# A change to a kernel

A Trainium2 kernel in Tile for eight cores. Each change is traced through the code before it is run; then its result is given, and at the end why.

## The inputs

The reference program's inputs, by name, type and shape, before any split over the cores:

~~~text
x: bfloat16 [16, 256, 28, 28]
L0_conv_centroids1: bfloat16 [256, 16, 9]
L0_conv_wsub1: bfloat16 [256, 9, 256]
L0_conv_bn1_gamma: bfloat16 [256]
L0_conv_bn1_beta: bfloat16 [256]
L0_conv_bn1_mean: bfloat16 [256]
L0_conv_bn1_var: bfloat16 [256]
L0_conv_centroids2: bfloat16 [256, 16, 9]
L0_conv_wsub2: bfloat16 [256, 9, 256]
L0_conv_bn2_gamma: bfloat16 [256]
L0_conv_bn2_beta: bfloat16 [256]
L0_conv_bn2_mean: bfloat16 [256]
L0_conv_bn2_var: bfloat16 [256]
L0_conv_se_w1: bfloat16 [256, 16]
L0_conv_se_b1: bfloat16 [16]
L0_conv_se_w2: bfloat16 [16, 256]
L0_conv_se_b2: bfloat16 [256]
~~~

## The kernel

This version passes the check below.

~~~python
import numpy as np
import ml_dtypes
import concourse.bass as bass
import concourse.tile as tile
from concourse import mybir
from concourse.kernels.custom_comms.mesh import tile_mesh_allgather_device
BF = mybir.dt.bfloat16
F32 = mybir.dt.float32
ALU = mybir.AluOpType
ACTF = mybir.ActivationFunctionType
AX = mybir.AxisListType
ET = mybir.EngineType
PSUM = bass.MemoryType.PSUM
DRAM = bass.MemoryType.DRAM
PADN = 904
UNITS = [(0, 16), (16, 12)]
def input_shard_spec():
    return {"x": (("core_a", "core_b", "hbm"), None, None, None)}
def _consts():
    p = np.arange(128)
    c = {}
    c["ident"] = np.eye(128)
    tmpl = np.zeros((128, 128))
    for g in range(4):
        for u in range(2):
            own = (p // 32 == g) & ((p // 16) % 2 == u)
            tmpl[own, 32 * g + 16 * u + 11] = -1.0
    c["tmpl"] = tmpl
    sel = np.zeros((128, 4, 32))
    for q in range(4):
        for pp in range(128):
            sel[pp, q, 8 * q + pp // 16] = 1.0
    c["sel"] = sel.reshape(128, 128)
    bf = np.concatenate([c["ident"], c["tmpl"], c["sel"]], axis=1).astype(ml_dtypes.bfloat16)
    f = np.zeros((128, 144), np.float32)
    f[:, 0:128] = (p[:, None] // 8 == p[None, :] // 8) / 8.0
    for j in range(8):
        f[:, 128 + j] = 2.0 * (p // 16 == j)
    f[:, 140] = np.where(p % 16 == 11, 0.0, 1.0)
    return bf, f
def kernel(tc, ins, outs):
    nc = tc.nc
    bfc_np, fc_np = _consts()
    bfc_d = nc.inline_tensor(bfc_np, name="bfc")
    fc_d = nc.inline_tensor(fc_np, name="fc")
    ones_d = nc.inline_tensor(np.ones((8, 16 * 480), ml_dtypes.bfloat16), name="onesrow")
    x = ins["x"]
    out = outs[0]
    I = lambda k: ins["L0_conv_" + k]
    from contextlib import ExitStack
    with ExitStack() as st:
        st.enter_context(nc.allow_low_precision(reason="bf16 tiles"))
        st.enter_context(nc.allow_non_contiguous_dma(reason="small parameter vectors"))
        cp = st.enter_context(tc.tile_pool(name="cp", bufs=1))
        wk = st.enter_context(tc.tile_pool(name="wk", bufs=2))
        dr = st.enter_context(tc.tile_pool(name="dr", bufs=1, space=DRAM))
        ps = st.enter_context(tc.tile_pool(name="ps", bufs=1, space=PSUM))
        nc.scalar.preload_act_table_set("natural_log_exp_and_others")
        bfc = cp.tile([128, 384], BF, name="bfc_s")
        fc = cp.tile([128, 144], F32, name="fc_s")
        nc.sync.dma_start(out=bfc[:], in_=bfc_d[:, :])
        nc.sync.dma_start(out=fc[:], in_=fc_d[:, :])
        ident = bfc[:, 0:128]
        tmpl = bfc[:, 128:256]
        xs = cp.tile([128, 2, 2, 784], BF, name="xs")
        for im in range(2):
            nc.sync.dma_start(out=xs[:, im], in_=x[im].rearrange("(h p) a b -> p h (a b)", p=128))
        par = cp.tile([128, 10, 2], BF, name="par")
        names = ["bn1_gamma", "bn1_beta", "bn1_mean", "bn1_var", "bn2_gamma", "bn2_beta", "bn2_mean", "bn2_var", "se_b2"]
        for j, nm in enumerate(names):
            nc.gpsimd.dma_start(out=par[:, j, :], in_=I(nm).rearrange("(h p) -> p h", p=128))
        w1 = cp.tile([128, 2, 16], BF, name="w1")
        nc.gpsimd.dma_start(out=w1[:], in_=I("se_w1").rearrange("(h p) r -> p h r", p=128))
        w2 = cp.tile([16, 256], BF, name="w2")
        nc.gpsimd.dma_start(out=w2[:], in_=I("se_w2")[:, :])
        b1 = cp.tile([16, 1], BF, name="b1")
        nc.gpsimd.dma_start(out=b1[:], in_=I("se_b1").rearrange("(p o) -> p o", o=1))
        NP = 4
        Pt = [cp.tile([128, 16, 480], BF, name=f"P{i}") for i in range(NP)]
        for i in range(NP):
            nc.gpsimd.memset(Pt[i][:].bitcast(F32), 0.0)
            for j in range(2):
                nc.gpsimd.dma_start(out=Pt[i][9 + j::16].rearrange("p t n -> p (t n)"), in_=ones_d[0:8, :])
        pad = cp.tile([128, 2, 2, PADN], BF, name="pad")
        nc.vector.memset(pad[:].bitcast(F32), 0.0)
        mT = [cp.tile([128, 480], BF, name=f"mT{i}") for i in range(2)]
        for i in range(2):
            nc.gpsimd.memset(mT[i][:], 0.0)
        pad_d = [dr.tile([2, 256, PADN], BF, name=f"pad_d{i}") for i in range(2)]
        stats = cp.tile([128, 4, 2, 6], F32, name="stats")
        mv = cp.tile([128, 4, 2], F32, name="mv")
        xf = xs[:].rearrange("p i h n -> p (i h) n")
        for j in range(4):
            for k in range(2):
                nc.vector.bn_stats(stats[:, j, k, :], xf[:, j, k * 392:(k + 1) * 392])
            nc.vector.bn_aggr(mv[:, j, :], stats[:, j, :, :])
        sq = cp.tile([128, 4], F32, name="sq")
        nc.vector.tensor_tensor(sq[:], mv[:, :, 0], mv[:, :, 0], op=ALU.mult)
        nc.vector.tensor_tensor(mv[:, :, 1], mv[:, :, 1], sq[:], op=ALU.add)
        gps = ps.tile([128, 4, 2], F32, name="gps", tag="acc0")
        nc.tensor.matmul(gps[:].rearrange("p a b -> p (a b)"), fc[:, 0:128], mv[:].rearrange("p a b -> p (a b)"), start=True, stop=True)
        gmv = cp.tile([128, 4, 2], F32, name="gmv")
        nc.vector.tensor_copy(gmv[:], gps[:])
        grs = cp.tile([128, 4], F32, name="grs")
        gnb = cp.tile([128, 4], F32, name="gnb")
        nc.vector.tensor_tensor(sq[:], gmv[:, :, 0], gmv[:, :, 0], op=ALU.mult)
        nc.vector.tensor_tensor(grs[:], gmv[:, :, 1], sq[:], op=ALU.subtract)
        nc.vector.tensor_scalar(grs[:], grs[:], 0.0, 1e-5, op0=ALU.max, op1=ALU.add)
        nc.scalar.activation(grs[:], grs[:], ACTF.Ln)
        nc.scalar.activation(grs[:], grs[:], ACTF.Exp, scale=-0.5)
        nc.vector.scalar_tensor_tensor(gnb[:], gmv[:, :, 0], -1.0, grs[:], op0=ALU.mult, op1=ALU.mult)
        def pad_in(dst, im, h):
            return pad[:, im, h, 0:900].rearrange("p (r c) -> p r c", c=30)[:, 1:29, 1:29]
        for im in range(2):
            for h in range(2):
                j = im * 2 + h
                nc.vector.tensor_scalar(pad_in(pad, im, h), xs[:, im, h].rearrange("p (r c) -> p r c", c=28),
                                        grs[:, j:j + 1], gnb[:, j:j + 1], op0=ALU.mult, op1=ALU.add)
            nc.sync.dma_start(out=pad_d[0][im].rearrange("(h p) n -> p h n", p=128), in_=pad[:, im])
        inv = cp.tile([128, 2, 2], F32, name="inv")
        shf = cp.tile([128, 2, 2], F32, name="shf")
        for cv in range(2):
            nc.vector.tensor_scalar(inv[:, cv, :], par[:, 4 * cv + 3, :], 1e-5, None, op0=ALU.add)
            nc.scalar.activation(inv[:, cv, :], inv[:, cv, :], ACTF.Ln)
            nc.scalar.activation(inv[:, cv, :], inv[:, cv, :], ACTF.Exp, scale=-0.5)
            nc.vector.tensor_tensor(inv[:, cv, :], inv[:, cv, :], par[:, 4 * cv, :], op=ALU.mult)
            nc.vector.tensor_tensor(shf[:, cv, :], inv[:, cv, :], par[:, 4 * cv + 2, :], op=ALU.mult)
            nc.vector.tensor_tensor(shf[:, cv, :], par[:, 4 * cv + 1, :], shf[:, cv, :], op=ALU.subtract)
        AT = [cp.tile([128, 32, 32], BF, name=f"AT{i}") for i in range(2)]
        BT = [None, None]
        lut = [cp.tile([128, 32, 256], BF, name=f"lut{i}") for i in range(2)]
        def prep(cv):
            BT[cv] = wk.tile([128, 32, 128], BF, name="BT", tag="BT", bufs=1)
            cn = wk.tile([128, 32, 9], BF, name="cn", tag="cn")
            nc.sync.dma_start(out=cn[:], in_=I(f"centroids{cv + 1}").rearrange("(t c) k s -> (c k) t s", c=8))
            T = wk.tile([128, 32, 128], BF, name="T", tag="e", bufs=3)
            nc.vector.tensor_copy(T[:], tmpl.unsqueeze(1).to_broadcast([128, 32, 128]))
            for j in range(8):
                nc.vector.tensor_scalar(T[:, :, 16 * j:16 * j + 9], cn[:], fc[:, 128 + j:129 + j], None, op0=ALU.mult)
            c2 = wk.tile([128, 32, 9], F32, name="c2", tag="c2", bufs=1)
            nc.vector.tensor_tensor(c2[:], cn[:], cn[:], op=ALU.mult)
            nsq = wk.tile([128, 32], F32, name="nsq", tag="nsq")
            nc.vector.tensor_reduce(nsq[:], c2[:], axis=AX.X, op=ALU.add)
            hi = wk.tile([128, 32], BF, name="hi", tag="hi")
            lo = wk.tile([128, 32], F32, name="lo", tag="lo")
            nc.vector.tensor_scalar(hi[:], nsq[:], -1.0, None, op0=ALU.mult)
            nc.vector.scalar_tensor_tensor(lo[:], nsq[:], -1.0, hi[:], op0=ALU.mult, op1=ALU.subtract)
            for j in range(8):
                nc.vector.tensor_scalar(T[:, :, 16 * j + 9], hi[:], fc[:, 128 + j:129 + j], 0.5, op0=ALU.mult, op1=ALU.mult)
                nc.vector.tensor_scalar(T[:, :, 16 * j + 10], lo[:], fc[:, 128 + j:129 + j], 0.5, op0=ALU.mult, op1=ALU.mult)
            for b in range(4):
                tp = ps.tile([128, 8, 128], BF, name="tp", tag="bz")
                for k in range(8):
                    nc.tensor.transpose(tp[:, k, :], T[:, 8 * b + k, :], ident)
                nc.vector.tensor_scalar(BT[cv][:, 8 * b:8 * b + 8, :], tp[:], fc[:, 140:141], None, op0=ALU.mult)
                for g in range(4):
                    nc.scalar.copy(AT[cv][32 * g:32 * g + 32, 8 * b:8 * b + 8, :], tp[32 * g:32 * g + 32, :, 32 * g:32 * g + 32])
            for hh in range(2):
                wP = wk.tile([128, 16, 256], BF, name="wP", tag="e", bufs=3)
                nc.gpsimd.memset(wP[:].bitcast(F32), 0.0)
                wv = I(f"wsub{cv + 1}").rearrange("(t j) s o -> s j t o", j=8)
                for s in range(9):
                    nc.sync.dma_start(out=wP[s::16], in_=wv[s][:, 16 * hh:16 * hh + 16, :])
                for q in range(4):
                    lg = [ps.tile([128, 2, 512], F32, name=f"lg{k}", tag=f"lg{k}") for k in range(2)]
                    for i in range(4):
                        for g in range(4):
                            tl = 4 * q + i
                            nc.tensor.matmul(lg[g // 2][32 * i:32 * i + 32, g % 2, 0:256], AT[cv][32 * g:32 * g + 32, 16 * hh + tl, :],
                                             wP[32 * g:32 * g + 32, tl, :], start=True, stop=True, tile_position=(32 * g, 32 * i))
                    for k in range(2):
                        for g2 in range(2):
                            g = 2 * k + g2
                            dst = lut[cv][:, 16 * hh + 4 * g + q, :]
                            if g2 == 0:
                                nc.vector.tensor_scalar(dst, lg[k][:, g2, 0:256], 0.5, None, op0=ALU.mult)
                            else:
                                nc.scalar.mul(dst, lg[k][:, g2, 0:256], 0.5)
        prep(0)
        ybn = cp.tile([128, 2, 2, 784], BF, name="ybn")
        ysum = cp.tile([128, 2, 2, 2], F32, name="ysum")
        H = [(cv, im, U, h) for cv in range(2) for im in range(2) for U in range(2) for h in range(2)]
        NH = len(H)
        state = {}
        def load_patches(n):
            cv, im, U, h = H[n]
            r0, nr = UNITS[U]
            P = Pt[n % NP]
            pv = pad_d[cv][im].rearrange("(t j) n -> j t n", j=8)
            for s in range(9):
                off = (r0 + s // 3) * 30 + s % 3
                nc.sync.dma_start(out=P[s::16, :, 0:nr * 30], in_=pv[:, 16 * h:16 * h + 16, off:off + nr * 30])
        def stage_B(n):
            cv, im, U, h = H[n]
            r0, nr = UNITS[U]
            P = Pt[n % NP]
            mt = mT[n % 2]
            pieces = []
            for pt in range(nr // 4):
                m = wk.tile([128, 8, 16], BF, name="m", tag="m")
                def piece(tb, pt=pt, m=m):
                    B = ps.tile([128, 512], F32, name="B", tag="bz")
                    for k in range(4):
                        tl = 4 * tb + k
                        nc.tensor.matmul(B[0:120, 128 * k:128 * k + 128],
                                         P[:, tl, 120 * pt:120 * pt + 120],
                                         BT[cv][:, 16 * h + tl, :], start=True, stop=True)
                    nc.vector.tensor_reduce(m[0:120, :, 4 * tb:4 * tb + 4].rearrange("p j t -> p t j"),
                                            B[0:120].rearrange("p (t j k) -> p t j k", t=4, j=8), axis=AX.X, op=ALU.max)
                def fin(pt=pt, m=m):
                    mp = ps.tile([128, 120], BF, name="mp", tag="bz")
                    nc.tensor.transpose(mp[:], m[0:120].rearrange("p j t -> p (j t)"), ident[0:120, 0:120])
                    nc.scalar.copy(mt[:, 120 * pt:120 * pt + 120], mp[:])
                for tb in range(4):
                    pieces.append(lambda tb=tb, f=piece: f(tb))
                pieces.append(fin)
            def send():
                md_ = dr.tile([8, 16, 480], BF, name=f"md{n}")
                nc.gpsimd.dma_start(out=md_[:].rearrange("j t n -> (j t) n"), in_=mt[:])
                nc.gpsimd.dma_start(out=P[11::16].rearrange("p t n -> p (t n)"), in_=md_[:].rearrange("j t n -> j (t n)"))
            pieces.append(send)
            return pieces
        def stage_A(n, q):
            cv, im, U, h = H[n]
            r0, nr = UNITS[U]
            N = nr * 28
            P = Pt[n % NP]
            if q == 0:
                state[n] = dict(e=wk.tile([128, 16, 448], BF, name="e", tag="e", bufs=3))
            e = state[n]["e"]
            lg = [ps.tile([128, 2, 512], F32, name=f"lg{k}", tag=f"lg{k}") for k in range(2)]
            for i in range(4):
                for g in range(4):
                    tl = 4 * q + i
                    nc.tensor.matmul(lg[g // 2][32 * i:32 * i + 32, g % 2, 0:N], AT[cv][32 * g:32 * g + 32, 16 * h + tl, :],
                                     P[32 * g:32 * g + 32, tl, 0:nr * 30].rearrange("p (r c) -> p r c", c=30)[:, :, 0:28],
                                     start=True, stop=True, tile_position=(32 * g, 32 * i))
            ev = e[:].rearrange("p (g q) n -> p g q n", q=4)
            for k in range(2):
                nc.scalar.activation(ev[:, 2 * k:2 * k + 2, q, 0:N], lg[k][:, :, 0:N], ACTF.Exp)
        def stage_Z(n):
            cv, im, U, h = H[n]
            N = UNITS[U][1] * 28
            e = state[n]["e"]
            Z = ps.tile([128, 512], F32, name="Z", tag="Z")
            for q in range(4):
                for g in range(4):
                    nc.tensor.matmul(Z[32 * g:32 * g + 32, 0:N], bfc[:, 256 + 32 * q:288 + 32 * q], e[:, 4 * g + q, 0:N],
                                     start=(q == 0), stop=(q == 3), tile_position=(0, 32 * g))
            lz = wk.tile([128, 448], F32, name="lz", tag="lz")
            R = wk.tile([128, 448], BF, name="R", tag="R")
            nc.scalar.activation(lz[:, 0:N], Z[:, 0:N], ACTF.Ln)
            nc.scalar.activation(R[:, 0:N], lz[:, 0:N], ACTF.Exp, scale=-1.0)
            Rd = dr.tile([8, 16, N], BF, name=f"Rd{n}")
            nc.sync.dma_start(out=Rd[:].rearrange("i j n -> j i n"), in_=R[:, 0:N])
            for k in range(2):
                Rf = wk.tile([128, 8 * 448], BF, name="Rb", tag="Rb", bufs=3)
                Rb = Rf[:, 0:8 * N].rearrange("p (j n) -> p j n", n=N)
                nc.sync.dma_start(out=Rf[:, 0:8 * N], in_=Rd[:, 8 * k:8 * k + 8, :].rearrange("i j n -> i (j n)").unsqueeze(1).to_broadcast([8, 16, 8 * N]))
                for jj in range(0, 8, 4):
                    j0 = 8 * k + jj
                    nc.vector.tensor_tensor(e[:, j0:j0 + 4, 0:N], e[:, j0:j0 + 4, 0:N], Rb[:, jj:jj + 4, :], op=ALU.mult)
        acc = [None, None]
        def stage_main(n, g):
            cv, im, U, h = H[n]
            r0, nr = UNITS[U]
            N = nr * 28
            e = state[n]["e"]
            if h == 0 and g == 0:
                for o in range(2):
                    acc[o] = ps.tile([128, 512], F32, name=f"acc{o}", tag=f"acc{o}")
            for q in range(4):
                for o in range(2):
                    nc.tensor.matmul(acc[o][:, 0:N], lut[cv][:, 16 * h + 4 * g + q, 128 * o:128 * o + 128], e[:, 4 * g + q, 0:N],
                                     start=(h == 0 and g == 0 and q == 0), stop=(h == 1 and g == 3 and q == 3))
            if h == 1 and g == 3:
                for o in range(2):
                    if cv == 0:
                        dst = pad[:, im, o, 0:900].rearrange("p (r c) -> p r c", c=30)[:, 1 + r0:1 + r0 + nr, 1:29]
                        nc.scalar.activation(dst, acc[o][:, 0:N].rearrange("p (r c) -> p r c", c=28), ACTF.Relu,
                                             bias=shf[:, 0, o:o + 1], scale=inv[:, 0, o:o + 1])
                    else:
                        nc.scalar.activation(ybn[:, im, o, r0 * 28:r0 * 28 + N], acc[o][:, 0:N], ACTF.Identity,
                                             bias=shf[:, 1, o:o + 1], scale=inv[:, 1, o:o + 1],
                                             accum_out=ysum[:, im, o, U:U + 1])
                if cv == 0 and U == 1:
                    nc.sync.dma_start(out=pad_d[1][im].rearrange("(h p) n -> p h n", p=128), in_=pad[:, im])
        load_patches(0)
        load_patches(1)
        with tc.manual_schedule(engines={ET.PE}):
            for n in range(NH + 2):
                if n == 6:
                    prep(1)
                if n + 2 < NH:
                    load_patches(n + 2)
                bp = stage_B(n + 2) if n + 2 < NH and H[n + 2][0] == 1 else []
                nb = len(bp)
                for q in range(4):
                    if n < NH:
                        stage_A(n, q)
                    lo, hi = nb * q // 4, nb * (q + 1) // 4
                    mid = (lo + hi) // 2
                    for f in bp[lo:mid]:
                        f()
                    if n >= 2:
                        stage_main(n - 2, q)
                    for f in bp[mid:hi]:
                        f()
                if n < NH:
                    stage_Z(n)
        ym = cp.tile([128, 2, 2], F32, name="ym")
        nc.vector.tensor_reduce(ym[:], ysum[:], axis=AX.X, op=ALU.add)
        ymb = cp.tile([128, 2, 2], BF, name="ymb")
        nc.vector.tensor_scalar(ymb[:], ym[:], 1.0 / 784.0, None, op0=ALU.mult)
        s1 = ps.tile([16, 2], F32, name="s1", tag="Z")
        for o in range(2):
            nc.tensor.matmul(s1[:], w1[:, o, :], ymb[:, :, o], start=(o == 0), stop=(o == 1))
        r1 = cp.tile([16, 2], BF, name="r1")
        b1f = cp.tile([16, 1], F32, name="b1f")
        nc.vector.tensor_copy(b1f[:], b1[:])
        nc.vector.tensor_scalar(r1[:], s1[:], b1f[:, 0:1], 0.0, op0=ALU.add, op1=ALU.max)
        s2 = ps.tile([128, 2, 2], F32, name="s2", tag="bz")
        for o in range(2):
            nc.tensor.matmul(s2[:, o, :], w2[:, 128 * o:128 * o + 128], r1[:], start=True, stop=True)
        hb = cp.tile([128, 2], F32, name="hb")
        nc.vector.tensor_scalar(hb[:], par[:, 8, :], 0.5, None, op0=ALU.mult)
        sg = cp.tile([128, 2, 2], F32, name="sg")
        for o in range(2):
            nc.scalar.activation(sg[:, o, :], s2[:, o, :], ACTF.Tanh, bias=hb[:, o:o + 1], scale=0.5)
        nc.vector.tensor_scalar(sg[:], sg[:], 0.5, 0.5, op0=ALU.mult, op1=ALU.add)
        mine = cp.tile([128, 2, 2, 784], BF, name="mine")
        for im in range(2):
            for o in range(2):
                j = im * 2 + o
                gx = wk.tile([128, 784], F32, name="gx", tag="e", bufs=3)
                nc.vector.tensor_scalar(gx[:], xs[:, im, o], grs[:, j:j + 1], gnb[:, j:j + 1], op0=ALU.mult, op1=ALU.add)
                nc.vector.scalar_tensor_tensor(gx[:], ybn[:, im, o], sg[:, o, im:im + 1], gx[:], op0=ALU.mult, op1=ALU.add)
                nc.vector.scalar_tensor_tensor(mine[:, im, o], gx[:], 0.0, xs[:, im, o], op0=ALU.max, op1=ALU.add)
        md = dr.tile([128, 3136], BF, name="md")
        ed = dr.tile([8, 128, 3136], BF, name="ed")
        nc.sync.dma_start(out=md[:], in_=mine[:].rearrange("p i h n -> p (i h n)"))
        tile_mesh_allgather_device(tc, ed[:], md[:], replica_groups=[list(range(8))])
        ov = out.rearrange("(r i) (h p) a b -> r p (i h) (a b)", i=2, h=2)
        for r in range(8):
            nc.sync.dma_start(out=ov[r], in_=ed[r].rearrange("p (j n) -> p j n", n=784))
~~~

## The check

Each version is built for the chip and then run in the instruction-level simulator with its race detector on. The run must end, and the outputs must be finite and agree with the reference within bounds. A version can fail by a data race, a semaphore race, a deadlock, NaN or inf, wrong values, a read of memory that it has not written, or a refusal by the build. The simulator fills memory that was never written with NaN and refuses most reads of bytes that still belong to an earlier tile. Tile gives a tile its slot at its first write; tiles of one tag take their slots in the order in which the code first writes them, while other ready work may be reordered; a deadlock over slots is found when the kernel is built. The race detector takes semaphore waits and drains, with what follows from them, as order. Queue order serves between TensorE's matmuls and transposes, except in the row-tile case below; on another engine it does not order a compute instruction's write after an earlier compute instruction's read, whatever the distance. It also counts as data races, when nothing orders them, two engines on one PSUM bank and 32-partition quadrant, reads included; two matmuls from different row tiles of one tiling mode into one bank and quadrant; and two Pool instructions in which different Q7 cores both read or both write the same 16 partitions, the cores being counted from each operand's start partition. A wait on an engine's compute instruction covers its earlier compute instructions. Most reads of SBUF or PSUM bytes last written under another tensor's name are refused, padding included.

## Change 1, to the kernel above

~~~diff
--- before.py
+++ after.py
@@ -149,7 +149,7 @@
                 nc.vector.tensor_scalar(T[:, :, 16 * j + 9], hi[:], fc[:, 128 + j:129 + j], 0.5, op0=ALU.mult, op1=ALU.mult)
                 nc.vector.tensor_scalar(T[:, :, 16 * j + 10], lo[:], fc[:, 128 + j:129 + j], 0.5, op0=ALU.mult, op1=ALU.mult)
             for b in range(4):
-                tp = ps.tile([128, 8, 128], BF, name="tp", tag="bz")
+                tp = ps.tile([128, 8, 128], BF, name="tp", tag="bz", bufs=2)
                 for k in range(8):
                     nc.tensor.transpose(tp[:, k, :], T[:, 8 * b + k, :], ident)
                 nc.vector.tensor_scalar(BT[cv][:, 8 * b:8 * b + 8, :], tp[:], fc[:, 140:141], None, op0=ALU.mult)
@@ -199,7 +199,7 @@
             for pt in range(nr // 4):
                 m = wk.tile([128, 8, 16], BF, name="m", tag="m")
                 def piece(tb, pt=pt, m=m):
-                    B = ps.tile([128, 512], F32, name="B", tag="bz")
+                    B = ps.tile([128, 512], F32, name="B", tag="bz", bufs=2)
                     for k in range(4):
                         tl = 4 * tb + k
                         nc.tensor.matmul(B[0:120, 128 * k:128 * k + 128],
@@ -208,7 +208,7 @@
                     nc.vector.tensor_reduce(m[0:120, :, 4 * tb:4 * tb + 4].rearrange("p j t -> p t j"),
                                             B[0:120].rearrange("p (t j k) -> p t j k", t=4, j=8), axis=AX.X, op=ALU.max)
                 def fin(pt=pt, m=m):
-                    mp = ps.tile([128, 120], BF, name="mp", tag="bz")
+                    mp = ps.tile([128, 120], BF, name="mp", tag="bz", bufs=2)
                     nc.tensor.transpose(mp[:], m[0:120].rearrange("p j t -> p (j t)"), ident[0:120, 0:120])
                     nc.scalar.copy(mt[:, 120 * pt:120 * pt + 120], mp[:])
                 for tb in range(4):
@@ -242,7 +242,7 @@
             cv, im, U, h = H[n]
             N = UNITS[U][1] * 28
             e = state[n]["e"]
-            Z = ps.tile([128, 512], F32, name="Z", tag="Z")
+            Z = ps.tile([128, 512], F32, name="Z", tag="bz", bufs=2)
             for q in range(4):
                 for g in range(4):
                     nc.tensor.matmul(Z[32 * g:32 * g + 32, 0:N], bfc[:, 256 + 32 * q:288 + 32 * q], e[:, 4 * g + q, 0:N],
@@ -261,19 +261,18 @@
                     j0 = 8 * k + jj
                     nc.vector.tensor_tensor(e[:, j0:j0 + 4, 0:N], e[:, j0:j0 + 4, 0:N], Rb[:, jj:jj + 4, :], op=ALU.mult)
         acc = [None, None]
-        def stage_main(n, g):
+        def stage_main(n, g, q):
             cv, im, U, h = H[n]
             r0, nr = UNITS[U]
             N = nr * 28
             e = state[n]["e"]
-            if h == 0 and g == 0:
+            if h == 0 and g == 0 and q == 0:
                 for o in range(2):
                     acc[o] = ps.tile([128, 512], F32, name=f"acc{o}", tag=f"acc{o}")
-            for q in range(4):
-                for o in range(2):
-                    nc.tensor.matmul(acc[o][:, 0:N], lut[cv][:, 16 * h + 4 * g + q, 128 * o:128 * o + 128], e[:, 4 * g + q, 0:N],
-                                     start=(h == 0 and g == 0 and q == 0), stop=(h == 1 and g == 3 and q == 3))
-            if h == 1 and g == 3:
+            for o in range(2):
+                nc.tensor.matmul(acc[o][:, 0:N], lut[cv][:, 16 * h + 4 * g + q, 128 * o:128 * o + 128], e[:, 4 * g + q, 0:N],
+                                 start=(h == 0 and g == 0 and q == 0), stop=(h == 1 and g == 3 and q == 3))
+            if h == 1 and g == 3 and q == 3:
                 for o in range(2):
                     if cv == 0:
                         dst = pad[:, im, o, 0:900].rearrange("p (r c) -> p r c", c=30)[:, 1 + r0:1 + r0 + nr, 1:29]
@@ -285,41 +284,41 @@
                                              accum_out=ysum[:, im, o, U:U + 1])
                 if cv == 0 and U == 1:
                     nc.sync.dma_start(out=pad_d[1][im].rearrange("(h p) n -> p h n", p=128), in_=pad[:, im])
-        load_patches(0)
-        load_patches(1)
+        for n in range(3):
+            load_patches(n)
         with tc.manual_schedule(engines={ET.PE}):
             for n in range(NH + 2):
                 if n == 6:
                     prep(1)
-                if n + 2 < NH:
-                    load_patches(n + 2)
+                if n + 3 < NH:
+                    load_patches(n + 3)
                 bp = stage_B(n + 2) if n + 2 < NH and H[n + 2][0] == 1 else []
                 nb = len(bp)
+                done = 0
                 for q in range(4):
                     if n < NH:
                         stage_A(n, q)
-                    lo, hi = nb * q // 4, nb * (q + 1) // 4
-                    mid = (lo + hi) // 2
-                    for f in bp[lo:mid]:
-                        f()
-                    if n >= 2:
-                        stage_main(n - 2, q)
-                    for f in bp[mid:hi]:
-                        f()
+                    for k in range(4):
+                        if n >= 2:
+                            stage_main(n - 2, q, k)
+                        upto = nb * (4 * q + k + 1) // 16
+                        for f in bp[done:upto]:
+                            f()
+                        done = upto
                 if n < NH:
                     stage_Z(n)
         ym = cp.tile([128, 2, 2], F32, name="ym")
         nc.vector.tensor_reduce(ym[:], ysum[:], axis=AX.X, op=ALU.add)
         ymb = cp.tile([128, 2, 2], BF, name="ymb")
         nc.vector.tensor_scalar(ymb[:], ym[:], 1.0 / 784.0, None, op0=ALU.mult)
-        s1 = ps.tile([16, 2], F32, name="s1", tag="Z")
+        s1 = ps.tile([16, 2], F32, name="s1", tag="bz", bufs=2)
         for o in range(2):
             nc.tensor.matmul(s1[:], w1[:, o, :], ymb[:, :, o], start=(o == 0), stop=(o == 1))
         r1 = cp.tile([16, 2], BF, name="r1")
         b1f = cp.tile([16, 1], F32, name="b1f")
         nc.vector.tensor_copy(b1f[:], b1[:])
         nc.vector.tensor_scalar(r1[:], s1[:], b1f[:, 0:1], 0.0, op0=ALU.add, op1=ALU.max)
-        s2 = ps.tile([128, 2, 2], F32, name="s2", tag="bz")
+        s2 = ps.tile([128, 2, 2], F32, name="s2", tag="bz", bufs=2)
         for o in range(2):
             nc.tensor.matmul(s2[:, o, :], w2[:, 128 * o:128 * o + 128], r1[:], start=True, stop=True)
         hb = cp.tile([128, 2], F32, name="hb")
~~~

### Trace

1. The diff, hunk by hunk.
 - prep: `tp` (tag "bz") gains `bufs=2`.
 - stage_B `piece`: `B` gains `bufs=2`, tag "bz".
 - stage_B `fin`: `mp` gains `bufs=2`, tag "bz".
 - stage_Z: `Z` moves from tag "Z" to tag "bz", two slots.
 - stage_main: takes a third argument `q`; one call now issues two matmuls instead of eight. The acc0/acc1 allocation, start, stop and evacuation conditions carry `q`.
 - Loop: three patch loads up front instead of two, `load_patches(n + 3)` instead of `n + 2`, and pieces of stage_B spread over sixteen points. This touches `Pt`, `pad_d`, `mT`, `m`.
 - Tail: `s1` moves to tag "bz", and `s1` and `s2` carry `bufs=2`.

2. PSUM space. The Trainium skill gives eight 2 KiB banks per partition. `lg0` and `lg1` are [2, 512] F32, 4096 B, two banks each: 4. `acc0` and `acc1` take one each: 6 (`gps` shares acc0). Tag "bz" holds `tp` at 8 x 128 x 2 = 2048 B, `B` at 2048 B, `Z` at 2048 B and smaller ones: one bank per slot, two slots: 8. Tag "Z" has no user left, since both `Z` and `s1` moved. The total was 8 and is 8. It fits.

3. Rotation of "bz". Could the joint tag deadlock? Inside iteration n the PE order is fixed by `manual_schedule`: pieces B, `mp`, then `Z` at the end. Each `B` is released by its `tensor_reduce`, each `mp` by `nc.scalar.copy`, each `Z` by the `ACTF.Ln` activation. Those readers depend on matmuls or transposes already issued into that tile. `fin` transposes `m`, produced by the reduces of four earlier pieces, and the reduces need no further "bz" slot. In the tail `s1` is read by the `r1` op before `s2` is needed, and there are two slots anyway. No cycle appears.

4. Accumulation in `acc`. For n-2 with h = 0, the first call is g = 0, q = 0: allocates, `start=True` for both `o`. Calls g = 0, q = 1 up to g = 3, q = 3 add. With h = 1 the sum continues, and g = 3, q = 3 sets `stop` and evacuates. That is 16 + 16 matmuls per `o`, as before. Stage_B and stage_A matmuls issued in between go to other banks, so a `start=True` there clears no bits of acc0 or acc1. The slices `16 * h + 4 * g + q` and `4 * g + q` are unchanged; the inner loop name `k` passes as `q`. Closed.

5. Piece schedule. For U = 0, nr = 16: 4 x 5 + 1 = 21 pieces. `upto = nb * (4 * q + k + 1) // 16` gives 1, 2, 3, 5, ... and at q = 3, k = 3 gives 21. For U = 1, nr = 12: 3 x 5 + 1 = 16 pieces, one per point. Every piece runs once, in order, and `send` comes last. `piece` and `fin` bind their own `pt` and `m`, and `n` and `mt` belong to the stage_B call. Closed.

6. Patch buffers. At iteration n, `load_patches(n + 3)` writes `Pt[(n + 3) % 4]`, which is `Pt[(n - 1) % 4]`. Its readers are `stage_A(n - 1)`, written in iteration n-1, and `stage_B(n - 1)`, written in iteration n-3. Both come earlier in the code, so the write after read is tracked. With three loads up front, loads 0, 1, 2 fill slots 0, 1, 2, and n = 0 loads 3 into slot 3. The buffers themselves suffice.

7. Source of the patches. `load_patches` reads `pv = pad_d[cv][im].rearrange("(t j) n -> j t n", j=8)`. `pad_d[0]` is filled before the loop for both images, so loads 0 to 7 are sound. Which lines write `pad_d[1]`? Only the line in stage_main: `nc.sync.dma_start(out=pad_d[1][im].rearrange(...), in_=pad[:, im])`, under `if cv == 0 and U == 1` inside the h = 1 end condition. The index is n = 8 cv + 4 im + 2 U + h. Image 0 is therefore written by half 3 (cv 0, im 0, U 1, h 1), image 1 by half 7.

8. When do these run? `stage_main(n - 2, q, k)` handles half 3 at n = 5, and its end condition is met at the last of the sixteen points, q = 3, k = 3. Half 8 is (1, 0, 0, 0), the first to read `pad_d[1][0]`. Before the change `n + 2 = 8` gave n = 6, one iteration after the write. After it, `n + 3 = 8` gives n = 5, and the call stands at the top of iteration 5, ahead of all stage_main calls of that iteration. The nine DMAs of `load_patches(8)` are thus traced before the only write of `pad_d[1][0]`.

9. Does any dependency pull the write ahead of the read? Dependencies follow the access history in code order. At the point of the load, `pad_d1` has no writer for image 0, so no read-after-write edge exists; the later store becomes a write after this read. The load is thus placed ahead of the store by its own edge, on every schedule. Nor does an earlier memset or other fill touch `pad_d[1]`: the zeroing covers `pad`, the SBUF tile, not its DRAM copy. At that point the tile has not even had its first write.

10. The second image repeats it: half 12 is (1, 1, 0, 0), loaded at n = 9, while `stage_main(7, ...)` ends at q = 3, k = 3 of iteration 9. Halves 9, 10, 11 load at n = 6, 7, 8, after the store of image 0, and 13, 14, 15 at n = 10, 11, 12, after the store of image 1. So exactly loads 8 and 12 precede their source.

11. What follows. The loads of half 8 read DRAM bytes never written and place them in `Pt[0]`, rows s::16. `stage_B(8)` at n = 6 and `stage_A(8)` at n = 8 would multiply them, so NaN would reach `e` and the output if the run went that far. The first thing met is the read itself.

12. Weighing. Space, accumulation, rotation and buffer reuse close. The certain fault is the read of `pad_d[1][0]` at n = 5 before its only write. It is met ahead of its consequence, NaN in the patches (E); as the bytes have no earlier writer, it is not stale but finite data (F). Because the edge is in code order rather than missing between concurrent accesses, a race (B) is less likely to be the report. The forecast is a failure by a read of memory that was never written.

Verdict before the run: it reads memory that it has not written, or goes out of bounds (chance of passing: 3 in 100).

### Result

The version produced NaN or inf.

~~~text
concourse.bass_interp.WorkerFailure: Worker process crashed during simulation: 1 (exit code 1), 2 (exit code 1), 3 (exit code 1), 4 (exit code 1), 5 (exit code 1), 6 (exit code 1), 7 (exit code 1), 8 (exit code 1)
Worker 1 raised bass_rust.NonfiniteError: pad_d1_152 has 61440 nan elements, 100%
(The other workers' errors are in this exception's `raised`, and on stderr.)
~~~

## Trying a fix

Step 8 found it: `pad_d1_152` is `pad_d[1]`, and 61440 = 8 x 16 x 480 is one patch DMA of `load_patches(8)`, all NaN. Step 10 adds half 12. Both loads must follow their image's store; the others can keep the change's early place.

~~~diff
--- before.py
+++ after.py
@@ -291,5 +291,6 @@
                 if n == 6:
                     prep(1)
-                if n + 3 < NH:
+                late = n + 3 < NH and H[n + 3][0] == 1 and H[n + 3][2:] == (0, 0)
+                if n + 3 < NH and not late:
                     load_patches(n + 3)
                 bp = stage_B(n + 2) if n + 2 < NH and H[n + 2][0] == 1 else []
@@ -306,4 +307,6 @@
                             f()
                         done = upto
+                if late:
+                    load_patches(n + 3)
                 if n < NH:
                     stage_Z(n)
~~~

`late` holds only at n = 5 and n = 9, so loads 8 and 12 follow the stores of halves 3 and 7 and gain a read-after-write edge. `stage_B` reads them one iteration later. Both fill `Pt[0]`, whose last readers are `stage_A(4)` and `stage_A(8)`, already issued. No space is added and no load is lost. The remaining risk is a fault in the joint "bz" tag or the interleaving that the NaN hid; step 3 finds no cycle there. Chance of passing: 92 in 100.

The patched version passed the check.

The run confirms that the patched version passes the whole check in the simulator; it was not run on a chip. It shows the two late loads only together, so neither is proven alone. The patch cures the fault: loads 8 and 12 now follow the store that they read. It gives up part of the added prefetch distance for half 8 and nearly all of it for half 12, which now load at the end of iterations 5 and 9 instead of behind `prep(1)` in 6 and near the top of 10 as before the change, while the other loads, the joint "bz" tag and the sixteen points stay as changed.

## Why change 1 failed

Dependencies are taken in code order, so a read traced before any write of its bytes has no producer to wait for. Before the change `n + 2` put half 8 in iteration 6 and half 12 in iteration 10, each after the `stage_main` call that stores its image; no other line kept that order.

On a chip this would do harm too (not run): the load comes before the store in the code, so those patches would hold whatever DRAM held, not the first convolution's output.

The trace in hindsight. Step 8 decided it, and steps 9 and 10 hold as well: nothing else fills `pad_d[1]`, and recounting the loads leaves 8 and 12 as those ahead of their source. The failing run does not separately show half 12. The counts of 8 banks, 21 and 16 pieces, and four patch buffers recount as given, and the patched version passes with all of them unchanged. Step 12 and the verdict name the right fault but the wrong kind of failure: they forecast a read of unwritten memory, reported ahead of any NaN, while the check reported NaN or inf. The unwritten bytes hold the NaN fill, and the nonfinite elements were reported in `pad_d1` itself, not in a later output.

To carry over. When a prefetch distance grows across a boundary where the loaded data is produced by the same loop, find the iteration and position of the producer's store, and compare it with the new load's position in code order for the first load past the boundary, and again for each later image or block that has its own store.
